# A change to a kernel

A Trainium2 kernel in raw Bass. Each change is traced through the code before it is run; then its result is given, and at the end why.

## The inputs

From the reference program:

~~~python
kernel_name = 'mk_conv_preact_d1_conv_nhwc384_r2_3da043'
_drawn_inputs = setup_inputs
def setup_inputs(seed: int=0):
    np.random.seed(seed)
    _w = jnp.asarray
    def _rec_inputs():
        import jax
        import jax.numpy as jnp
        _gk = jax.random.key(seed)
        x = 0.0001064 + 1 * jax.random.normal(jax.random.fold_in(_gk, 1), (2, 128, 128, 192), jnp.float32)
        return x
    x = _rec_inputs()
    def _L0_conv_setup():
        import jax, jax.numpy as jnp
        import numpy as np
        WINDOW = (1, 5, 20)
        FILL = 1.0
        def box_sum(x, axis, w):
            if w == 1:
                return x
            lo = w // 2
            hi = w - lo - 1
            xm = jnp.moveaxis(x, axis, -1)
            shp = xm.shape
            xr = xm.reshape(-1, 1, shp[-1])
            k = jnp.ones((1, 1, w), x.dtype)
            y = jax.lax.conv_general_dilated(xr, k, window_strides=(1,), padding=[(lo, hi)])
            return jnp.moveaxis(y.reshape(shp), -1, axis)
        key = jax.random.key(seed)
        x = jax.random.normal(key, (2, 128, 128, 192), dtype=jnp.float32)
        return {'x': x}
    _L0_conv_all = _L0_conv_setup()
    _L0_conv_in = {k: v for k, v in _L0_conv_all.items() if k in ()}
    del _L0_conv_all
    return {'x': x}
def setup_inputs(seed=0):
    import zlib
    import numpy as np
    out = dict(_drawn_inputs(seed))
    spreads = {}
    factors = {}
    for name, (base, spread) in spreads.items():
        noise = np.random.default_rng([zlib.crc32(name.encode()), seed]).standard_normal(out[name].shape)
        drawn = base * np.exp(spread * noise) if base else spread * noise
        out[name] = jnp.asarray(drawn.astype(out[name].dtype))
    for name, factor in factors.items():
        out[name] = (out[name] * factor).astype(out[name].dtype)
    return out
~~~

## The kernel

This version passes the check below. Lines that stand in the diff are not repeated here, as marked.

~~~python
from contextlib import ExitStack
import concourse.bass as bass
from concourse import mybir
F32 = mybir.dt.float32
ALU = mybir.AluOpType
ACT = mybir.ActivationFunctionType
AX = mybir.AxisListType
BATCH, ROWS, W, C = 2, 128, 128, 192
GROUPS = 32
GC = C // GROUPS
W_WIN, C_WIN = 5, 20
W_LO = W_WIN // 2
C_LO = C_WIN // 2
C_HI = C_WIN - C_LO - 1
EPS = 1e-5
TINY = 1e-26
CA = 128
CB = C - CA
NA = CA + C_LO
B0 = CA - C_HI - 1
NB = C - B0
PAIR = 2
STEP = 8
# ... lines 24 to 46 stand in the diff
    if not static(count) or count > 0:
        eng.wait_ge(sem, count)
def window_ratio_kernel(nc, x, out):
    ctx = ExitStack()
    with ctx:
        sb = lambda name, shape: ctx.enter_context(nc.sbuf_tensor(name, shape, F32))
# ... lines 53 to 66 stand in the diff
        b20b = sb("b20b", [128, PAIR, NB])
# ... lines 68 to 80 stand in the diff
        ssq_c = sb("ssq_c", [128, CA + 2 * CB])
        inv_var = sb("inv_var", [128, 2])
        S = [ps("S0"), ps("S1")]
        U = [ps("U0"), ps("U1")]
        D = [ps("D0"), ps("D1")]
        N = [ps("N0"), ps("N1")]
        mean_ps = D[0][:, PCOLS:PCOLS + GROUPS]
# ... lines 88 to 94 stand in the diff
        c1_mean_ready = sem("c1_mean_ready")
        raw_centred = sem("raw_centred")
        consts_ready = sem("consts_ready")
        pool_own = sem("pool_own")
        dve_own = sem("dve_own")
        mean_sum_ready = sem("mean_sum_ready")
        mean_in_psum = sem("mean_in_psum")
        ssq_ready = sem("ssq_ready")
        var_in_psum = sem("var_in_psum")
        mean_ready = sem("mean_ready")
        b20_ready = sem("b20_ready")
        xc_ready = sem("xc_ready")
        xc2_ready = sem("xc2_ready")
        s_ready = sem("s_ready")
        u_ready = sem("u_ready")
        s2_ready = sem("s2_ready")
        us_ready = sem("us_ready")
        d_ready = sem("d_ready")
        n_ready = sem("n_ready")
        r0_ready = sem("r0_ready")
        q_ready = sem("q_ready")
        measured = sem("measured")
        t1_ready = sem("t1_ready")
        t2_ready = sem("t2_ready")
        ratio_ready = sem("ratio_ready")
# ... lines 120 to 175 stand in the diff
            def band(ap, conditions):
                nc.gpsimd.memset(ap, 1.0).then_inc(pool_own, 1)
                own[0] += 1
                for base, channel, pattern in conditions:
                    pool.wait_ge(pool_own, own[0])
                    nc.gpsimd.affine_select(out=ap, in_=ap, compare_op=ALU.is_ge, fill=0.0, base=base,
                                            pattern=pattern, channel_multiplier=channel)\
                      .then_inc(pool_own, 1)
                    own[0] += 1
            band(b5[:, :], [(W_LO, -1, [[1, W]]), (W_LO, 1, [[-1, W]])])
            band(b20a[:, :], [(C_HI, -1, [[1, NA]]), (C_LO, 1, [[-1, NA]])])
            band(b20b[:, :, :], [
# ... lines 188 to 228 stand in the diff
                    source = S[k % 2][:, 0:PCOLS]
                wait_count(act, n_ready, n - 1)
                nc.scalar.activation(s2[k % 2][:, :], source, ACT.Square).then_inc(s2_ready, 1)
                act.wait_ge(u_ready, n + 1)
                wait_count(act, d_ready, n - 1)
                nc.scalar.activation(u[k % 2][:, :], U[k % 2][:, 0:PCOLS], ACT.Copy).then_inc(us_ready, 1)
            def take_root(n, k):
                act.wait_ge(d_ready, n + 1)
                wait_count(act, q_ready, n - 1)
                nc.scalar.activation(r0[k % 2][:, :], D[k % 2][:, 0:PCOLS], ACT.Abs_reciprocal_sqrt,
                                     bias=tiny_bias[:, 0:1]).then_inc(r0_ready, 1)
            def square_root(n, k):
# ... lines 241 to 283 stand in the diff
            def box5_raw(n):
                for r in range(PAIR):
                    row, half = (HOME[0] * STEP) + PAIR * n + r, slice(CB * r, CB * (r + 1))
                    nc.tensor.matmul(S[n % 2][:, 128 * r:128 * (r + 1)], xs[:, row, 0:CA], b5[:, :],
                                     start=True, stop=True)
# ... lines 289 to 302 stand in the diff
                o = bank[:, 0:PCOLS].rearrange("p (r c) -> p r c", r=PAIR)
                nc.tensor.matmul(o[:, 0, 0:NA], data[:, 0:128], b20a_r[b][:, :], start=True, stop=False,
                                 skip_group_check=True)
                nc.tensor.matmul(o[:, 1, 0:NA], data[:, 128:256], b20a_r[b][:, :], start=False, stop=False,
                                 skip_group_check=True)
                return nc.tensor.matmul(o[:, :, B0:C], data[:, 256:384], b20b_r[b][:, :, :], start=False, stop=True,
                                        skip_group_check=True)
            def second_stage(n, k, b, extra=None):
                pe.wait_ge(us_ready, n + 1)
                wait_count(pe, t1_ready, n - 1)
                mm = box20(D[k % 2], u[k % 2], b)
                if extra is not None:
                    mm = extra()
                mm.then_inc(d_ready, 1)
                pe.wait_ge(s2_ready, n + 1)
                wait_count(pe, t2_ready, n - 1)
# ... lines 319 to 340 stand in the diff
                    pe.wait_ge(loaded0[n // (PPS * LOAD_STEPS)], 16)
                wait_count(pe, raw_kept, n - 1)
                box5_raw(n).then_inc(s_ready, 1)
            average_means(0).then_inc(mean_in_psum, 1)
# ... lines 345 to 365 stand in the diff
            def link(ins):
# ... lines 367 to 398 stand in the diff
                  .then_inc(b20_ready, 1)
            def quotient(n, k):
                dve.wait_ge(q_ready, n + 1)
# ... lines 402 to 422 stand in the diff
                    if k % QUAD == QUAD - 1:
                        finish(t, n, k, b)
            def sum_and_spread_tiles():
                dve.wait_ge(mean_sum_ready, 1)
                link(nc.vector.tensor_copy(mean_tiles[:, 0:C].rearrange("p (g c) -> p g c", g=GROUPS),
                                           mean_sum[:, :].unsqueeze(2).to_broadcast([128, GROUPS, GC])))
                nc.vector.tensor_copy(mean_tiles[:, C:C + CB], mean_tiles[:, CA:C]).then_inc(mean_tiles_ready, 1)
            def spread_c1_mean():
                dve.wait_ge(mean_tiles_in_psum, 1)
                for j in range(TILES):
                    col = mean_tiles_ps[:, j // 2:j // 2 + 1]
                    last = nc.vector.tensor_scalar(c1_mean[:, 128 * j:128 * (j + 1)], c1_row[:, :], col, None,
                                                   ALU.mult)
                last.then_inc(c1_mean_ready, 1)
            nc.vector.memset(tiny_bias[:, :], -TINY)
            link(nc.vector.memset(c1_row[:, :], float(W_WIN)))
            for e in range(W_LO):
                for w in (e, W - 1 - e):
                    last = nc.vector.memset(c1_row[:, w:w + 1], float(W_LO + 1 + e))
            link(last)
# ... lines 443 to 483 stand in the diff
    import numpy as np
    import concourse.bacc as bacc
    from concourse.bass_utils import run_bass_kernel_spmd
    nc = bacc.Bacc("TRN2", target_bir_lowering=False, num_devices=1)
    x = np.ascontiguousarray(x)
    x_dram = nc.dram_tensor("x", x.shape, F32, kind="ExternalInput").ap()
    out_dram = nc.dram_tensor("out", x.shape, F32, kind="ExternalOutput").ap()
    window_ratio_kernel(nc, x_dram, out_dram)
    r = run_bass_kernel_spmd(nc, [{"x": x}], core_ids=[0])
    return r.results[0]["out"]
~~~

## The check

Each version is built for the chip and then run in the instruction-level simulator with its race detector on. The run must end, and the outputs must be finite and agree with the reference within bounds. A version can fail by a data race, a semaphore race, a deadlock, NaN or inf, wrong values, a read of memory that it has not written, or a refusal by the build. The simulator fills memory that was never written with NaN and refuses most reads of bytes that still belong to an earlier tile.

## Change 1, to the kernel above

~~~diff
--- before.py
+++ after.py
@@ -24,23 +24,26 @@
 PPS = STEP // PAIR
 STEPS = ROWS // STEP
 TOTAL = BATCH * STEPS
+PAIRS = STEPS * PPS
 PCOLS = PAIR * C
 TILES = PCOLS // 128
 QUAD = 2
-SLOTS = 24
-HOME = (8, 0)
-CHUNK = 32
-CHUNKS = ROWS // CHUNK
-SPC = CHUNK // STEP
-STATS_FROM = 5
-STATS_STEPS = 2
-COEF_STEP = STEPS - 2
-MEAN_PAIR, VAR_PAIR = 0, 5
-HALF_COUNT = CHUNK * GC // 2
-TRIPLES = 2 * CHUNKS
-RAW = STEPS // 2
+RING = 4
+LEAD = 3
+RAW = 10
+SLOTS = RAW + STEPS
+HOME = (RAW, 0)
 LOADS = 8
 LOAD_STEPS = STEPS // LOADS
+BLOCK = 32
+BLOCKS = ROWS // BLOCK
+SPB = BLOCK // STEP
+LATE_SETS = ((0, 3), (1, 2))
+TRIPLES = (2 * BLOCKS, 2 * len(LATE_SETS))
+COUNT = tuple(ROWS * GC // n for n in TRIPLES)
+STATS_FROM = 7
+STATS_STEPS = 4
+MEAN_AT, VAR_AT = (STEPS - 1, 0), (STEPS - 1, 3)
 def static(v):
     return isinstance(v, int)
 def wait_count(eng, sem, count):
@@ -53,14 +56,14 @@
         ps = lambda name: ctx.enter_context(nc.psum_tensor(name, [128, 512], F32))
         sem = lambda name: ctx.enter_context(nc.semaphore(name))
         xs = sb("xs", [128, SLOTS * STEP, C])
-        xc = [sb(f"xc{i}", [128, PPS, PCOLS]) for i in range(2)]
-        xc2 = [sb(f"xc2_{i}", [128, PPS, PCOLS]) for i in range(2)]
+        xc = sb("xc", [128, RING, PCOLS])
+        xc2 = sb("xc2", [128, RING, PCOLS])
         s2 = [sb(f"s2_{i}", [128, PCOLS]) for i in range(2)]
         u = [sb(f"u_{i}", [128, PCOLS]) for i in range(2)]
         r0 = [sb(f"r0_{i}", [128, PCOLS]) for i in range(2)]
         q = [sb(f"q_{i}", [128, PCOLS]) for i in range(2)]
         t1 = sb("t1", [128, PPS, PCOLS])
-        t2 = sb("t2", [128, PPS, PCOLS])
+        t2 = sb("t2", [128, QUAD, PCOLS])
         b5 = sb("b5", [128, W])
         b5d = sb("b5d", [128, W])
         b20a = sb("b20a", [128, NA])
@@ -68,13 +71,13 @@
         b20a_r = [sb(f"b20a_r{b}", [128, NA]) for b in range(BATCH)]
         b20b_r = [sb(f"b20b_r{b}", [128, PAIR, NB]) for b in range(BATCH)]
         mean_c = [sb(f"mean_c{b}", [128, C]) for b in range(BATCH)]
-        averager = sb("averager", [128, 128])
+        averager = [sb(f"averager{b}", [128, 128]) for b in range(BATCH)]
         c1_row = sb("c1_row", [128, W])
         c1_mean = sb("c1_mean", [128, PCOLS])
         mean_tiles = sb("mean_tiles", [128, CA + 2 * CB])
         tiny_bias = sb("tiny_bias", [128, 1])
-        triples = sb("triples", [128, GROUPS, TRIPLES, 3])
-        dev = sb("dev", [128, GROUPS, TRIPLES])
+        triples = [sb(f"triples{b}", [128, GROUPS, TRIPLES[b], 3]) for b in range(BATCH)]
+        dev = sb("dev", [128, GROUPS, TRIPLES[0]])
         mean_sum = sb("mean_sum", [128, GROUPS])
         dev_sum = sb("dev_sum", [128, GROUPS])
         m2_sum = sb("m2_sum", [128, GROUPS])
@@ -88,7 +91,7 @@
         var_ps = D[1][:, PCOLS:PCOLS + 2]
         mean_tiles_ps = D[1][:, PCOLS + 2:PCOLS + 4]
         loaded0 = [sem(f"loaded0_{j}") for j in range(LOADS)]
-        loaded1 = [sem(f"loaded1_{j}") for j in range(CHUNKS)]
+        loaded1 = [sem(f"loaded1_{j}") for j in range(len(LATE_SETS))]
         raw_kept = sem("raw_kept")
         mean_tiles_ready = sem("mean_tiles_ready")
         mean_tiles_in_psum = sem("mean_tiles_in_psum")
@@ -120,56 +123,47 @@
         out_ready = sem("out_ready")
         stored = [sem("stored0"), sem("stored1")]
         block = ctx.enter_context(nc.Block())
-        def x_rows(step, b, first=0, count=STEP):
-            at = (step - b * STEPS + HOME[b]) * STEP + first
-            return xs[:, bass.ds(at, count), :]
+        def x_rows(n, b, pairs=1):
+            return xs[:, bass.ds((n - b * PAIRS) * PAIR + HOME[b] * STEP, pairs * PAIR), :]
         def dram_rows(t, b, step, count):
             return t[b, bass.ds((step - b * STEPS) * STEP, count * STEP), :, :].rearrange("h w c -> w h c")
-        def tiles_of(rows, c0, c1):
-            return rows.rearrange("p (n r) c -> p n r c", r=PAIR)[:, :, :, c0:c1]
-        def raw_box(n, count=1):
+        def raw_box(n, pairs=1):
             flat = xs[:, 0:RAW * STEP, :].rearrange("p r c -> p (r c)")
-            return flat[:, bass.ds(n * PCOLS, count * PCOLS)]
-        def centre(eng, ops, t, b, buf):
-            if not (static(t) and t < 2):
-                eng.wait_ge(s_ready, PPS * (t - 1))
-            wait_count(eng, xc2_ready, t - 1)
+            return flat[:, bass.ds(n * PCOLS, pairs * PCOLS)]
+        def centre(eng, ops, n, k, b):
+            wait_count(eng, s_ready, n - RING + 1)
+            wait_count(eng, xc2_ready, n - RING + 1)
             for c0, c1 in ((0, CA), (CA, C)):
-                to = xc[buf][:, :, PAIR * c0:PAIR * c1].rearrange("p n (r c) -> p n r c", r=PAIR)
-                mean = mean_c[b][:, c0:c1].unsqueeze(1).unsqueeze(1).to_broadcast([128, PPS, PAIR, c1 - c0])
-                last = ops.tensor_tensor(to, tiles_of(x_rows(t, b), c0, c1), mean, ALU.subtract)
+                to = xc[:, k % RING, PAIR * c0:PAIR * c1].rearrange("p (r c) -> p r c", r=PAIR)
+                mean = mean_c[b][:, c0:c1].unsqueeze(1).to_broadcast([128, PAIR, c1 - c0])
+                last = ops.tensor_tensor(to, x_rows(n, b)[:, :, c0:c1], mean, ALU.subtract)
             last.then_inc(xc_ready, 1)
         @block.sync
         def _(sp):
             for j in range(LOADS):
-                at = (HOME[0] + j * LOAD_STEPS) * STEP
-                sp.dma_start(xs[:, at:at + LOAD_STEPS * STEP, :],
+                sp.dma_start(x_rows(j * LOAD_STEPS * PPS, 0, LOAD_STEPS * PPS),
                              dram_rows(x, 0, j * LOAD_STEPS, LOAD_STEPS)).then_inc(loaded0[j], 16)
             def store(t, b, parity):
                 sp.wait_ge(out_ready, (PPS // QUAD) * (t + 1))
-                sp.dma_start(dram_rows(out, b, t, 1), x_rows(t, b)).then_inc(stored[parity], 16)
+                sp.dma_start(dram_rows(out, b, t, 1), x_rows(PPS * t, b, PPS)).then_inc(stored[parity], 16)
             def load1(t):
-                at = (HOME[1] + t) * STEP
-                sp.dma_start(xs[:, at:at + STEP, :], dram_rows(x, 1, STEPS + t, 1)).then_inc(loaded1[t // SPC], 16)
-            for t in range(RAW + 1):
-                store(t, 0, t % 2)
+                arrived = next(loaded1[j] for j, blocks in enumerate(LATE_SETS) if t // SPB in blocks)
+                sp.dma_start(x_rows(PAIRS + PPS * t, 1, PPS), dram_rows(x, 1, STEPS + t, 1)).then_inc(arrived, 16)
+            for t in range(STEPS):
                 if t < RAW:
                     sp.wait_ge(s2_ready, PPS * (t + 1))
                     load1(t)
-                if t:
+                store(t, 0, t % 2)
+                if 0 < t <= STEPS - RAW:
                     sp.wait_ge(stored[(t - 1) % 2], 16 * ((t - 1) // 2 + 1))
                     load1(RAW + t - 1)
-            store(RAW + 1, 0, 1)
-            with sp.Fori(RAW // 2 + 1, STEPS // 2) as i:
-                store(2 * i, 0, 0)
-                store(2 * i + 1, 0, 1)
             with sp.Fori(STEPS // 2, STEPS) as i:
                 store(2 * i, 1, 0)
                 store(2 * i + 1, 1, 1)
             for parity in range(2):
                 sp.wait_ge(stored[parity], 16 * TOTAL // 2)
-        def wait_loaded1(eng, chunk):
-            eng.wait_ge(loaded1[chunk], 16 * SPC)
+        def wait_loaded1(eng, j):
+            eng.wait_ge(loaded1[j], 16 * SPB * len(LATE_SETS[j]))
         @block.gpsimd
         def _(pool):
             own = [0]
@@ -188,41 +182,49 @@
                 (B0 - CA + C_HI, -1, [[CB, PAIR], [1, NB]]), (CA - B0 + C_LO, 1, [[-CB, PAIR], [-1, NB]]),
                 (0, 1, [[-CB, PAIR], [0, NB]]), (CB - 1, -1, [[CB, PAIR], [0, NB]])])
             pool.wait_ge(pool_own, own[0])
-            nc.gpsimd.memset(averager[:, :], 1.0 / (TRIPLES * 128)).then_inc(consts_ready, 1)
-            def centre_raw(t):
-                box = raw_box(PPS * t, PPS).rearrange("p (n w) -> p n w", n=PPS)
-                nc.gpsimd.tensor_tensor(box, box, c1_mean[:, :].unsqueeze(1).to_broadcast([128, PPS, PCOLS]),
+            nc.gpsimd.memset(averager[1][:, :], 1.0 / (TRIPLES[1] * 128))
+            nc.gpsimd.memset(averager[0][:, :], 1.0 / (TRIPLES[0] * 128)).then_inc(consts_ready, 1)
+            def centre_raw(n):
+                box = raw_box(n, QUAD).rearrange("p (n w) -> p n w", n=QUAD)
+                nc.gpsimd.tensor_tensor(box, box, c1_mean[:, :].unsqueeze(1).to_broadcast([128, QUAD, PCOLS]),
                                         ALU.subtract).then_inc(raw_centred, 1)
+            def step(t, b, raw=False):
+                for k in range(0, PPS, QUAD):
+                    if raw:
+                        centre_raw(PPS * t + k)
+                    for m in range(k + QUAD, k + 2 * QUAD):
+                        centre(pool, nc.gpsimd, PPS * t + m, m, b)
             for j in range(LOADS):
                 pool.wait_ge(loaded0[j], 16)
+            pool.wait_ge(raw_kept, PPS * RAW)
+            pool.wait_ge(mean_ready, 1)
             pool.wait_ge(c1_mean_ready, 1)
-            pool.wait_ge(raw_kept, PPS * RAW)
-            centre_raw(0)
-            pool.wait_ge(mean_ready, 1)
-            centre(pool, nc.gpsimd, 1, 0, 1)
-            centre_raw(1)
-            with pool.Fori(1, RAW // 2) as i:
-                for buf in range(2):
-                    centre(pool, nc.gpsimd, 2 * i + buf, 0, buf)
-                    centre_raw(2 * i + buf)
-            with pool.Fori(RAW // 2, STEPS // 2) as i:
-                for buf in range(2):
-                    centre(pool, nc.gpsimd, 2 * i + buf, 0, buf)
-            for j in range(CHUNKS):
+            step(0, 0, True)
+            with pool.Fori(1, RAW) as t:
+                step(t, 0, True)
+            with pool.Fori(RAW, STEPS - 1) as t:
+                step(t, 0)
+            for n in (PAIRS - 2, PAIRS - 1):
+                centre(pool, nc.gpsimd, n, n, 0)
+            for j in range(len(LATE_SETS)):
                 wait_loaded1(pool, j)
             pool.wait_ge(mean_ready, 2)
-            with pool.Fori(STEPS // 2, STEPS) as i:
-                for buf in range(2):
-                    centre(pool, nc.gpsimd, 2 * i + buf, 1, buf)
+            for n in (PAIRS, PAIRS + 1):
+                centre(pool, nc.gpsimd, n, n, 1)
+            with pool.Fori(STEPS, TOTAL - 1) as t:
+                step(t, 1)
+            for n in (2 * PAIRS - 2, 2 * PAIRS - 1):
+                centre(pool, nc.gpsimd, n, n, 1)
         @block.scalar
         def _(act):
             def square_xc(t, buf):
                 act.wait_ge(xc_ready, t + 1)
                 wait_count(act, u_ready, PPS * (t - 1))
                 nc.scalar.activation(xc2[buf][:, :, :], xc[buf][:, :, :], ACT.Square).then_inc(xc2_ready, 1)
-            def first_stage(n, t, k, raw):
+            def first_stage(t, k, raw):
+                n = PPS * t + k
                 if raw:
-                    act.wait_ge(raw_centred, t + 1)
+                    act.wait_ge(raw_centred, (PPS // QUAD) * t + k // QUAD + 1)
                     source = raw_box(n)
                 else:
                     act.wait_ge(s_ready, n + 1)
@@ -241,43 +243,39 @@
                 act.wait_ge(r0_ready, n + 1)
                 wait_count(act, t2_ready, n - 1)
                 nc.scalar.activation(q[k % 2][:, :], r0[k % 2][:, :], ACT.Square).then_inc(q_ready, 1)
-            def square_xc(t, half, buf):
-                if half == 0:
-                    act.wait_ge(xc_ready, t + 1)
-                    wait_count(act, u_ready, PPS * (t - 1))
-                part = slice(half * PPS // 2, (half + 1) * PPS // 2)
-                ins = nc.scalar.activation(xc2[buf][:, part, :], xc[buf][:, part, :], ACT.Square)
-                if half:
-                    ins.then_inc(xc2_ready, 1)
-            def two_steps(i, raw=False, to_raw=False, last=False):
-                for k in range(2 * PPS):
-                    n = 2 * PPS * i + k
-                    end = k == 2 * PPS - 1
+            def square_xc(n, k):
+                act.wait_ge(xc_ready, n + 1)
+                wait_count(act, u_ready, n - RING + 1)
+                nc.scalar.activation(xc2[:, k % RING, :], xc[:, k % RING, :], ACT.Square).then_inc(xc2_ready, 1)
+            def step(t, raw=False, to_raw=False, last=False):
+                for k in range(PPS):
+                    n = PPS * t + k
+                    end = k == PPS - 1
                     if not (last and end):
-                        first_stage(n + 1, 2 * i + (k + 1) // PPS, k + 1, to_raw if end else raw)
+                        first_stage(t + end, 0 if end else k + 1, to_raw if end else raw)
                     take_root(n, k)
-                    if k % PPS in (1, 2) and not (last and k >= PPS):
-                        square_xc(2 * i + k // PPS + 1, k % PPS - 1, (k // PPS + 1) % 2)
+                    if not (last and k + LEAD >= PPS):
+                        square_xc(n + LEAD, k + LEAD)
                     square_root(n, k)
             act.wait_ge(consts_ready, 2)
             for n in range(PPS * RAW):
                 act.wait_ge(s_ready, n + 1)
                 nc.scalar.activation(raw_box(n), S[n % 2][:, 0:PCOLS], ACT.Copy).then_inc(raw_kept, 1)
-            for half in range(2):
-                square_xc(0, half, 0)
-            first_stage(0, 0, 0, True)
-            two_steps(0, True, True)
-            with act.Fori(1, RAW // 2 - 1) as i:
-                two_steps(i, True, True)
-            two_steps(RAW // 2 - 1, True, False)
-            with act.Fori(RAW // 2, TOTAL // 2 - 1) as i:
-                two_steps(i)
-            two_steps(TOTAL // 2 - 1, last=True)
+            for n in range(LEAD):
+                square_xc(n, n)
+            first_stage(0, 0, True)
+            step(0, True, True)
+            with act.Fori(1, RAW - 1) as t:
+                step(t, True, True)
+            step(RAW - 1, True, False)
+            with act.Fori(RAW, TOTAL - 1) as t:
+                step(t)
+            step(TOTAL - 1, last=True)
         @block.tensor
         def _(pe):
             def box5(bank, data, k, weights):
                 for j in range(TILES):
-                    tile = data[(k // PPS) % 2][:, k % PPS, 128 * j:128 * (j + 1)]
+                    tile = data[:, k % RING, 128 * j:128 * (j + 1)]
                     mm = nc.tensor.matmul(bank[k % 2][:, 128 * j:128 * (j + 1)], tile, weights[:, :],
                                           start=True, stop=True)
                 return mm
@@ -289,14 +287,12 @@
                     mm = nc.tensor.matmul(S[n % 2][half, 128 * PAIR:PCOLS], xs[:, row, CA:C], b5[:, :],
                                           start=True, stop=True)
                 return mm
-            def first_stage(n, t, k, raw):
+            def first_stage(n, k, raw):
                 if not raw:
-                    if k % PPS == 0:
-                        pe.wait_ge(xc_ready, t + 1)
+                    pe.wait_ge(xc_ready, n + 1)
                     wait_count(pe, s2_ready, n - 1)
                     box5(S, xc, k, b5).then_inc(s_ready, 1)
-                if k % PPS == 0:
-                    pe.wait_ge(xc2_ready, t + 1)
+                pe.wait_ge(xc2_ready, n + 1)
                 wait_count(pe, us_ready, n - 1)
                 box5(U, xc2, k, b5d).then_inc(u_ready, 1)
             def box20(bank, data, b):
@@ -319,22 +315,22 @@
                 box20(N[k % 2], s2[k % 2], b).then_inc(n_ready, 1)
             def average_means(b):
                 pe.wait_ge(mean_sum_ready, b + 1)
-                return nc.tensor.matmul(mean_ps, averager[:, :], mean_sum[:, :], start=True, stop=True)
+                return nc.tensor.matmul(mean_ps, averager[b][:, :], mean_sum[:, :], start=True, stop=True)
             def average_tiles(to, data):
                 for j in range(2):
-                    mm = nc.tensor.matmul(to[:, j:j + 1], data[:, 128 * j:128 * (j + 1)], averager[:, 0:1],
+                    mm = nc.tensor.matmul(to[:, j:j + 1], data[:, 128 * j:128 * (j + 1)], averager[0][:, 0:1],
                                           start=True, stop=True)
                 return mm
             def average_squares(b):
                 pe.wait_ge(ssq_ready, b + 1)
                 return average_tiles(var_ps, ssq_c)
-            def two_steps(i, b, raw=False, to_raw=False, last=False, extras=None):
-                for k in range(2 * PPS):
-                    n = 2 * PPS * i + k
-                    end = k == 2 * PPS - 1
+            def step(t, b, raw=False, to_raw=False, last=False, extras=None):
+                for k in range(PPS):
+                    n = PPS * t + k
+                    end = k == PPS - 1
                     if not (last and end):
-                        first_stage(n + 1, 2 * i + (k + 1) // PPS, k + 1, to_raw if end else raw)
-                    second_stage(n, k, b, (extras or {}).get(k))
+                        first_stage(n + 1, k + 1, to_raw if end else raw)
+                    second_stage(n, k, b, extras.get((t, k)) if extras else None)
             pe.wait_ge(consts_ready, 2)
             for n in range(PPS * RAW):
                 if n % (PPS * LOAD_STEPS) == 0:
@@ -345,21 +341,21 @@
             pe.wait_ge(mean_tiles_ready, 1)
             average_tiles(mean_tiles_ps, mean_tiles).then_inc(mean_tiles_in_psum, 1)
             average_squares(0).then_inc(var_in_psum, 1)
-            first_stage(0, 0, 0, True)
+            first_stage(0, 0, True)
             pe.wait_ge(b20_ready, 1)
-            two_steps(0, 0, True, True)
-            with pe.Fori(1, RAW // 2 - 1) as i:
-                two_steps(i, 0, True, True)
+            step(0, 0, True, True)
+            with pe.Fori(1, RAW - 1) as t:
+                step(t, 0, True, True)
             pe.wait_ge(raw_kept, PPS * RAW)
-            two_steps(RAW // 2 - 1, 0, True, False)
-            with pe.Fori(RAW // 2, COEF_STEP // 2) as i:
-                two_steps(i, 0)
-            two_steps(COEF_STEP // 2, 0, extras={MEAN_PAIR: lambda: average_means(1),
-                                                 VAR_PAIR: lambda: average_squares(1)})
+            step(RAW - 1, 0, True, False)
+            with pe.Fori(RAW, MEAN_AT[0]) as t:
+                step(t, 0)
+            for t in range(MEAN_AT[0], STEPS):
+                step(t, 0, extras={MEAN_AT: lambda: average_means(1), VAR_AT: lambda: average_squares(1)})
             pe.wait_ge(b20_ready, 2)
-            with pe.Fori(STEPS // 2, TOTAL // 2 - 1) as i:
-                two_steps(i, 1)
-            two_steps(TOTAL // 2 - 1, 1, last=True)
+            with pe.Fori(STEPS, TOTAL - 1) as t:
+                step(t, 1)
+            step(TOTAL - 1, 1, last=True)
         @block.vector
         def _(dve):
             own = [0]
@@ -367,32 +363,40 @@
                 own[0] += 1
                 ins.then_inc(dve_own, 1)
                 dve.wait_ge(dve_own, own[0])
-            def measure(b, chunk, g0, count):
-                at = (HOME[b] + SPC * chunk) * STEP
+            def measure(b, j, g0, count):
                 for g in range(count):
-                    rows = xs[:, at:at + CHUNK, bass.ds((g0 + g) * GC, GC)]
-                    to = triples[:, bass.ds(g0 + g, 1), 2 * chunk:2 * chunk + 2, :]
+                    home = HOME[b] * STEP
+                    rows = xs[:, home:home + ROWS, bass.ds((g0 + g) * GC, GC)]\
+                        .rearrange("p (a r) c -> p a r c", r=BLOCK)
+                    if b:
+                        first, second = LATE_SETS[j]
+                        rows = rows[:, first:second + 1:second - first, :, :]
+                    else:
+                        rows = rows[:, j, :, :]
+                    to = triples[b][:, bass.ds(g0 + g, 1), 2 * j:2 * j + 2, :]
                     last = nc.vector.bn_stats(to.rearrange("p g a b -> p (g a b)"), rows)
                 return last
-            def sum_means():
-                nc.vector.tensor_reduce(mean_sum[:, :], triples[:, :, :, 1], AX.X, ALU.add).then_inc(mean_sum_ready, 1)
+            def sum_means(b):
+                nc.vector.tensor_reduce(mean_sum[:, :], triples[b][:, :, :, 1], AX.X, ALU.add)\
+                  .then_inc(mean_sum_ready, 1)
             def spread_mean(b):
                 mean_g = mean_ps.unsqueeze(2)
                 nc.vector.tensor_copy(mean_c[b][:, :].rearrange("p (g c) -> p g c", g=GROUPS),
                                       mean_g.to_broadcast([128, GROUPS, GC])).then_inc(mean_ready, 1)
-                link(nc.vector.tensor_tensor(dev[:, :, :], triples[:, :, :, 1],
-                                             mean_g.to_broadcast([128, GROUPS, TRIPLES]), ALU.subtract))
-            def sum_squares():
-                link(nc.vector.tensor_tensor(dev[:, :, :], dev[:, :, :], dev[:, :, :], ALU.mult))
-                link(nc.vector.tensor_reduce(dev_sum[:, :], dev[:, :, :], AX.X, ALU.add))
-                link(nc.vector.tensor_reduce(m2_sum[:, :], triples[:, :, :, 2], AX.X, ALU.add))
-                link(nc.vector.scalar_tensor_tensor(m2_sum[:, :], dev_sum[:, :], float(HALF_COUNT), m2_sum[:, :],
+                link(nc.vector.tensor_tensor(dev[:, :, 0:TRIPLES[b]], triples[b][:, :, :, 1],
+                                             mean_g.to_broadcast([128, GROUPS, TRIPLES[b]]), ALU.subtract))
+            def sum_squares(b):
+                d = dev[:, :, 0:TRIPLES[b]]
+                link(nc.vector.tensor_tensor(d, d, d, ALU.mult))
+                link(nc.vector.tensor_reduce(dev_sum[:, :], d, AX.X, ALU.add))
+                link(nc.vector.tensor_reduce(m2_sum[:, :], triples[b][:, :, :, 2], AX.X, ALU.add))
+                link(nc.vector.scalar_tensor_tensor(m2_sum[:, :], dev_sum[:, :], float(COUNT[b]), m2_sum[:, :],
                                                     ALU.mult, ALU.add))
                 link(nc.vector.tensor_copy(ssq_c[:, 0:C].rearrange("p (g c) -> p g c", g=GROUPS),
                                            m2_sum[:, :].unsqueeze(2).to_broadcast([128, GROUPS, GC])))
                 nc.vector.tensor_copy(ssq_c[:, C:C + CB], ssq_c[:, CA:C]).then_inc(ssq_ready, 1)
             def fold_variance(b):
-                link(nc.vector.tensor_scalar(inv_var[:, :], var_ps, 1.0 / HALF_COUNT, EPS, ALU.mult, ALU.add))
+                link(nc.vector.tensor_scalar(inv_var[:, :], var_ps, 1.0 / COUNT[0], EPS, ALU.mult, ALU.add))
                 link(nc.vector.reciprocal(inv_var[:, :], inv_var[:, :]))
                 nc.vector.tensor_scalar(b20a_r[b][:, :], b20a[:, :], inv_var[:, 0:1], None, ALU.mult)
                 nc.vector.tensor_scalar(b20b_r[b][:, :, :], b20b[:, :, :], inv_var[:, 1:2], None, ALU.mult)\
@@ -402,21 +406,22 @@
                 nc.vector.scalar_tensor_tensor(t1[:, k, :], D[k % 2][:, 0:PCOLS], -TINY, q[k % 2][:, :],
                                                ALU.add, ALU.mult).then_inc(t1_ready, 1)
                 dve.wait_ge(n_ready, n + 1)
-                nc.vector.scalar_tensor_tensor(t2[:, k, :], N[k % 2][:, 0:PCOLS], TINY, q[k % 2][:, :],
+                nc.vector.scalar_tensor_tensor(t2[:, k % QUAD, :], N[k % 2][:, 0:PCOLS], TINY, q[k % 2][:, :],
                                                ALU.add, ALU.mult).then_inc(t2_ready, 1)
             def finish(t, n, k, b):
-                f = lambda a: a[:, k - QUAD + 1:k + 1, :].rearrange("p a b -> p (a b)")
-                rows = x_rows(t, b, PAIR * (k - QUAD + 1), PAIR * QUAD).rearrange("p a b -> p (a b)")
+                flat = lambda a: a.rearrange("p a b -> p (a b)")
+                ratio = flat(t1[:, k - QUAD + 1:k + 1, :])
+                rows = flat(x_rows(n - QUAD + 1, b, QUAD))
                 dve.wait_ge(t2_ready, n + 1)
-                nc.vector.scalar_tensor_tensor(f(t1), f(t1), 2.0, f(t2), ALU.add, ALU.mult)\
+                nc.vector.scalar_tensor_tensor(ratio, ratio, 2.0, flat(t2[:, :, :]), ALU.add, ALU.mult)\
                   .then_inc(ratio_ready, 1)
                 dve.wait_ge(ratio_ready, (PPS // QUAD) * t + k // QUAD + 1)
-                nc.vector.scalar_tensor_tensor(rows, f(t1), 1.0, rows, ALU.min, ALU.add).then_inc(out_ready, 1)
+                nc.vector.scalar_tensor_tensor(rows, ratio, 1.0, rows, ALU.min, ALU.add).then_inc(out_ready, 1)
             def step(t, b, before=None, after=None):
                 for k in range(PPS):
                     n = PPS * t + k
-                    if before and k in before:
-                        before[k]()
+                    if before and (t, k) in before:
+                        before[t, k]()
                     quotient(n, k)
                     if after:
                         after(k)
@@ -443,41 +448,41 @@
             dve.wait_ge(consts_ready, 1)
             nc.vector.scalar_tensor_tensor(b5d[:, :], b5[:, :], -1.0, c1_row[:, :], ALU.mult, ALU.mult)\
               .then_inc(consts_ready, 1)
-            for j in range(CHUNKS):
-                for load in range(j * LOADS // CHUNKS, (j + 1) * LOADS // CHUNKS):
+            for j in range(BLOCKS):
+                for load in range(j * LOADS // BLOCKS, (j + 1) * LOADS // BLOCKS):
                     dve.wait_ge(loaded0[load], 16)
                 last = measure(0, j, 0, GROUPS)
             link(last)
-            sum_means()
+            sum_means(0)
             sum_and_spread_tiles()
             dve.wait_ge(mean_in_psum, 1)
             spread_mean(0)
             dve.wait_ge(mean_ready, 1)
-            centre(dve, nc.vector, 0, 0, 0)
+            for n in range(QUAD):
+                centre(dve, nc.vector, n, n, 0)
             spread_c1_mean()
-            sum_squares()
+            sum_squares(0)
             dve.wait_ge(var_in_psum, 1)
             fold_variance(0)
             with dve.Fori(0, STATS_FROM) as t:
                 step(t, 0)
             share = GROUPS // (STATS_STEPS * PPS)
-            for turn, chunk in enumerate((0, 2, 1, 3)):
-                wait_loaded1(dve, chunk)
+            for j in range(len(LATE_SETS)):
+                wait_loaded1(dve, j)
                 with dve.Fori(0, STATS_STEPS) as s:
-                    step(STATS_FROM + STATS_STEPS * turn + s, 0,
-                         after=lambda k: measure(1, chunk, share * PPS * s + share * k, share).then_inc(measured, 1))
-            dve.wait_ge(measured, CHUNKS * STATS_STEPS * PPS)
-            sum_means()
-            with dve.Fori(STATS_FROM + CHUNKS * STATS_STEPS, COEF_STEP) as t:
-                step(t, 0)
+                    step(STATS_FROM + STATS_STEPS * j + s, 0,
+                         after=lambda k: measure(1, j, share * (PPS * s + k), share).then_inc(measured, 1))
+            dve.wait_ge(measured, len(LATE_SETS) * STATS_STEPS * PPS)
+            sum_means(1)
             def take_mean():
-                dve.wait_ge(q_ready, PPS * COEF_STEP + MEAN_PAIR + 1)
+                dve.wait_ge(q_ready, PPS * MEAN_AT[0] + MEAN_AT[1] + 1)
                 spread_mean(1)
             def take_variance():
-                dve.wait_ge(q_ready, PPS * COEF_STEP + VAR_PAIR + 1)
+                dve.wait_ge(q_ready, PPS * VAR_AT[0] + VAR_AT[1] + 1)
                 fold_variance(1)
-            step(COEF_STEP, 0, before={0: take_mean, 1: sum_squares})
-            step(COEF_STEP + 1, 0, before={VAR_PAIR - PPS: take_variance})
+            for t in range(STATS_FROM + len(LATE_SETS) * STATS_STEPS, STEPS):
+                step(t, 0, before={MEAN_AT: take_mean, (MEAN_AT[0], MEAN_AT[1] + 1): lambda: sum_squares(1),
+                                   VAR_AT: take_variance})
             with dve.Fori(STEPS, TOTAL) as t:
                 step(t, 1)
 def kernel(x):
~~~

### Trace

1. Hunks in order.
   - Constants: SLOTS 26, RAW 10, HOME (10, 0), RING 4, LEAD 3, two late sets, TRIPLES (8, 4), COUNT (96, 192).
   - Buffers: `xs` grows, `xc`/`xc2` become rings of four pairs, `t2` shrinks to QUAD, and `averager` and `triples` become per batch. `loaded1` becomes two semaphores.
   - Helpers: `x_rows` takes pairs, and `centre` works per pair.
   - sync: loads and stores are reordered.
   - gpsimd: two averagers, `centre_raw` per two pairs, `centre` two pairs ahead.
   - scalar and tensor: loops go by step, with `square_xc` per pair.
   - vector: `measure`, sums and variance take `b`; coefficient work moves to step 15.

2. Space. Does `xs` still fit? In bytes per partition: `xs` 208*768 = 159744; xc and xc2 12288; s2, u, r0, q 12288; t1 6144; t2 3072; b5 and b5d 1024; b20a and b20b 552+592; the `_r` copies 2288; mean_c 1536; averagers 1024; c1_row 512; c1_mean 1536; mean_tiles 1024; tiny_bias 4; triples 3072+1536; dev 1024; three sums 384; ssq_c 1024; inv_var 8. The sum is 210676. The Trainium skill's SBUF page gives about 208 KiB usable, 212992. The old total was 211700 (xs −12288, xc and xc2 +12288, t2 +3072, averager −512, triples −1536), so the new version is 1024 smaller and fits.

3. Geometry. Batch 0 pair n sits at row 2n+80. The last load, j=7, covers rows 192..207, inside 208. Raw boxes 0..39 fill 40*384 = 15360 elements, which is exactly slots 0..9. Batch 1 step t sits in slot t. No raw box overlaps a batch 0 home slot.

4. Overwrites by `load1`. For t<10 `sp.wait_ge(s2_ready, PPS * (t + 1))` covers the last read of raw boxes 4t..4t+3; the pool's in-place write precedes that read through `raw_centred`. For t=1..6, `load1(RAW + t - 1)` fills slot 9+t, home of batch 0 step t−1. It waits for that store: at t=6, `stored[1]` ≥ 48 counts stores 1, 3, 5, and store 7 is not issued yet. No later DMA can fill that count. All 16 steps get loaded (0..9, 10..15).

5. `loaded1`. Steps 0..3 and 12..15 go to semaphore 0, and 4..11 to semaphore 1. Each wait asks 16*4*2 = 128, the whole total, so partial completions of several DMAs cannot satisfy it early.

6. Can the vector engine wait for set 0 forever? It waits after steps 0..6, when `out_ready` is 14. Load 15 is behind store(6), which needs 14. It goes through. Set 1 is waited for after steps 7..10 (`out_ready` 22). Load 9 needs `s2_ready` 40 and store(8) needs 18; both are met.

7. The centre ring. Pairs: vector does 0, 1; pool step 0 does 2, 3, 4, 5; step 1 does 6..9; step 14 does 58..61; then 62, 63, 64, 65. Step 16 does 66..69, step 30 reaches 125, then 126, 127. Each appears once, with slot k%4 equal to n%4. Reuse of slot n needs ACT and PE done with n−4: `xc2_ready` ≥ n−3 and `s_ready` ≥ n−3. For n=44, `s_ready` ≥ 41 follows the first non-raw read, since the raw loop left 40. For raw pairs PE does not read `xc`. The reuse is guarded.

8. Two engines increment `xc_ready`. Can pool's first increment come before the vector's two? Pool waits `c1_mean_ready`, raised by an instruction behind both vector centres in a strict FIFO queue. The counts 1, 2 belong to the vector and 3 onward to pool.

9. ACT and PE at the start. ACT squares 0, 1, 2 and pool centres 2, 3 without needing `xc2_ready`. At k=1, `first_stage` for pair 2 needs `raw_centred` ≥ 2, given by `centre_raw(2)`, which is behind only centres 2, 3. At k=3 pair 4 needs `raw_centred` 3; that is behind centre 5, needing `xc2_ready` 2. `square_xc(6)` needs centre 6, needing `xc2_ready` 3. None depends on itself. `xc2` reuse waits `u_ready` ≥ n−3. In the last step only k=0 squares, n=127.

10. Raw to non-raw. Pool step 9 centres 40, 41 after `centre_raw(38)`. PE waits `raw_kept` ≥ 40 before step 9, whose k=3 writes S[0] for pair 40, so the last ACT copies are over. `first_stage(t + end, ...)` gives t=10, k=0, and buffer parity holds.

11. `t2` with two slots. Pair k=2 rewrites slot 0, which `finish` at k=1 read. The wait `dve.wait_ge(ratio_ready, ...)` stands after that reader and before the next quotient. The rows of `finish`, `x_rows(n - QUAD + 1, b, QUAD)`, are 4*192 = 768 elements, equal to 2*384.

12. Statistics. For batch 0, `rows[:, j, :, :]` holds 32*6 = 192 elements, 96 per triple, and two loads of 16 rows cover each block. For batch 1, slice 0:4:3 picks blocks 0, 3 and 1:3:1 picks 1, 2: 384 elements, 192 per triple, matching COUNT[1]. Groups: share is 2, g0 runs 0..30, all 32 covered twice; `measured` reaches 32. Averager[1] is 1/(4*128). Variance uses averager[0] and 1/96 for both: 1024*96 = 98304 = 128*128*6. Correct. Is `bn_stats` legal on 384 elements with three free dimensions and a stepped slice? The Trainium skill does not say what its size limit is; the operand starts in dim 0 partitions and the inner steps stay in the row. This remains a small risk.

13. Averager order. The memset of averager[1] has no increment and precedes that of averager[0] on the same queue. Each Q7 core does its share in order, and the increment needs all eight cores, so `consts_ready` covers both.

14. Step 15 dependencies. PE at (15,0) waits `mean_sum_ready` 2, sent after vector step 14, which needs PE only through pair 59. `take_mean` needs `q_ready` 61; ACT reaches it after `square_xc(63)` and before `square_xc(64)`. The new mean releases pool's centre 64, which ACT wants at k=1. At (15,3) PE does `first_stage(64)` first; its `xc2` is then available. `average_squares(1)` needs `ssq_ready` 2, sent before quotient 61. `take_variance` needs `q_ready` 64, which needs `t2_ready` 62, from quotient 61. No cycle appears.

15. Banks there. k=0 uses D[0], where `mean_ps` lies, and k=3 uses D[1], where `var_ps` lies. ACT's reads end before `q_ready` 61 or 64, and PE's next writes (pairs 62, 65) wait `t1_ready` 61 or 64, behind the vector's reads. `b20a_r[1]` is written before `b20_ready` 2, and PE waits for it. No collision is possible.

16. Leftovers. The printed changes replace every use of CHUNK, HALF_COUNT, COEF_STEP and `tiles_of`. The first `square_xc` definition is dead. Stores in the last loop share semaphores but are waited on only in full.

17. Weighing. No fault was found. The riskiest new access is the load of batch 1 into slots 10..15, closed by `sp.wait_ge(stored[(t - 1) % 2], 16 * ((t - 1) // 2 + 1))`. The remaining doubt is the builder's acceptance of the wider `bn_stats` operand. The forecast is a pass.

Verdict before the run: it passes the check (chance of passing: 84 in 100).

### Result

The version passed the check.

## Why change 1 passed

A near version failed with a data race:

~~~text
RaceCondition: Single-core race (core 0)
WRITE(t1) without proper synchronization with prior op READ(t1) which is DVE instruction #163, but this WRITE is only synchronized with DVE instructions through #162.
Prior Instruction I-2129 : DVE TensorScalarPtr out=[dt.float32@xs_set:R[DVE_tmp_2127][[39936, 128], [1, 768]]] in=[dt.float32@t1_set:[[768, 128], [1, 768]], 1, dt.float32@xs_set:R[DVE_tmp_2127][[39936, 128], [1, 768]]] op0=AluOpType.min reverse0=False op1=AluOpType.add reverse1=False apply_transpose=False is_tensor_scalar_addr=False is_scalar_tensor_tensor=True is_tensor_tensor_scan=False negate_second_output=False  update:S[out_ready]++1
[cut]
~~~

From that version to this one (the hunks that bear on the fault; one other is left out):

~~~diff
--- before.py
+++ after.py
@@ -63,5 +63,5 @@
         r0 = [sb(f"r0_{i}", [128, PCOLS]) for i in range(2)]
         q = [sb(f"q_{i}", [128, PCOLS]) for i in range(2)]
-        t1 = sb("t1", [128, QUAD, PCOLS])
+        t1 = sb("t1", [128, PPS, PCOLS])
         t2 = sb("t2", [128, QUAD, PCOLS])
         b5 = sb("b5", [128, W])
@@ -404,5 +404,5 @@
             def quotient(n, k):
                 dve.wait_ge(q_ready, n + 1)
-                nc.vector.scalar_tensor_tensor(t1[:, k % QUAD, :], D[k % 2][:, 0:PCOLS], -TINY, q[k % 2][:, :],
+                nc.vector.scalar_tensor_tensor(t1[:, k, :], D[k % 2][:, 0:PCOLS], -TINY, q[k % 2][:, :],
                                                ALU.add, ALU.mult).then_inc(t1_ready, 1)
                 dve.wait_ge(n_ready, n + 1)
@@ -410,11 +410,12 @@
                                                ALU.add, ALU.mult).then_inc(t2_ready, 1)
             def finish(t, n, k, b):
-                f = lambda a: a[:, :, :].rearrange("p a b -> p (a b)")
-                rows = x_rows(n - QUAD + 1, b, QUAD).rearrange("p a b -> p (a b)")
+                flat = lambda a: a.rearrange("p a b -> p (a b)")
+                ratio = flat(t1[:, k - QUAD + 1:k + 1, :])
+                rows = flat(x_rows(n - QUAD + 1, b, QUAD))
                 dve.wait_ge(t2_ready, n + 1)
-                nc.vector.scalar_tensor_tensor(f(t1), f(t1), 2.0, f(t2), ALU.add, ALU.mult)\
+                nc.vector.scalar_tensor_tensor(ratio, ratio, 2.0, flat(t2[:, :, :]), ALU.add, ALU.mult)\
                   .then_inc(ratio_ready, 1)
                 dve.wait_ge(ratio_ready, (PPS // QUAD) * t + k // QUAD + 1)
-                nc.vector.scalar_tensor_tensor(rows, f(t1), 1.0, rows, ALU.min, ALU.add).then_inc(out_ready, 1)
+                nc.vector.scalar_tensor_tensor(rows, ratio, 1.0, rows, ALU.min, ALU.add).then_inc(out_ready, 1)
             def step(t, b, before=None, after=None):
                 for k in range(PPS):
~~~

The place that could most easily have broken is the reuse of `t1` on the vector engine. In `finish`, the wait on `ratio_ready` covers the `ALU.add, ALU.mult` instruction, but the `ALU.min` instruction reads `t1` after it.

In the near version `t1` had QUAD = 2 slots. The `t1` write of the next `quotient` landed on slot 0 with nothing waiting for that read. The message names the `ALU.min` read (#163, `update:S[out_ready]++1`) and says the write is synchronized only through #162, likely the ratio instruction. The writer is likely `t1[:, k % QUAD, :]`.

Here `sb("t1", [128, PPS, PCOLS])` has four slots. The read after k=1 covers slots 0 and 1, while the next writes go to 2 and 3. Slot 0 is rewritten only in the next step, after the k=3 `finish` has waited for a later `ratio_ready`, which comes from an instruction behind that read in the vector queue. Slots 2 and 3 are covered likewise by the next step's k=1 `finish`.

`t2` can have two slots because its only reader is the ratio instruction, and that one is waited for.

The rule, that program order on the vector engine does not clear a rewrite, comes from the message. Harm on the chip from the near version: not run.

The trace in hindsight. The forecast was right. Step 11 decided the part nearest the danger: it closed the two-slot `t2` by the `ratio_ready` wait. It did not ask the same about `t1`, whose last reader stands behind that wait, so the four slots that keep it safe were never named. Step 17 ranked the loads into slots 10..15 as riskiest, but the near version broke on `t1`. Recounted and holding: 210676 bytes, 128 per late set, centres up to 127, and 1024*96 = 98304. Step 12 left the `bn_stats` operand open; the result settles that the build accepts it and the values agree.

To carry over. When a change shrinks a buffer or rewrites the lines that reuse it, find the last reader of each slot and check that some wait or explicit drain before the rewrite covers that reader, or a later compute instruction of the same vector queue, and not merely the instruction before it.
